# Limiting how many indirect row scatters the GpSimd queue keeps outstanding in the expert-row dispatch

A Trainium2 kernel in raw Bass, reviewed for correctness before it was run.

## The reference

~~~python
import numpy as np
import jax
import jax.numpy as jnp
def _softmax(x, axis=-1):
    return jax.nn.softmax(x, axis=axis)
def _gelu(x):
    return jax.nn.gelu(x, approximate=True)
def _silu(x):
    return jax.nn.silu(x)
def _sigmoid(x):
    return jax.nn.sigmoid(x)
def _layernorm(x, axis=-1, eps=1e-05):
    m = jnp.mean(x, axis=axis, keepdims=True)
    v = jnp.var(x, axis=axis, keepdims=True)
    return (x - m) / jnp.sqrt(v + eps)
def _scatter_add(tgt, idx, src, axis=0):
    return tgt.at[idx].add(src)
def _segment_sum(src, seg, n):
    return jax.ops.segment_sum(src, seg, n)
kernel_name = 'mk_metaformer_d1_conv_nchw256_r4_fcadaa'
def setup_inputs(seed: int=0):
    np.random.seed(seed)
    _w = jnp.asarray
    def _rec_inputs():
        import jax
        import jax.numpy as jnp
        _gk = jax.random.key(seed)
        x = -0.0003929 + 0.9999 * jax.random.normal(jax.random.fold_in(_gk, 1), (64, 64, 16, 16), jnp.float32)
        return x
    x = _rec_inputs()
    def _L0_conv_setup():
        import jax, jax.numpy as jnp
        import numpy as np
        A_BIT = 4
        W_BIT = 4
        EPS = 1e-05
        def _ste_round(x, n):
            return x + jax.lax.stop_gradient(jnp.round(x * n) / n - x)
        def quant_act(x):
            n = float(2 ** A_BIT - 1)
            return _ste_round(jnp.clip(x, 0.0, 1.0), n)
        def quant_weight(w):
            n = float(2 ** W_BIT - 1)
            t = jnp.tanh(w)
            t = t / (2.0 * jnp.max(jnp.abs(t))) + 0.5
            return 2.0 * _ste_round(t, n) - 1.0
        def batchnorm(x, gamma, beta):
            mean = jnp.mean(x, axis=(0, 2, 3), keepdims=True)
            var = jnp.var(x, axis=(0, 2, 3), keepdims=True)
            xn = (x - mean) * jax.lax.rsqrt(var + EPS)
            return xn * gamma[None, :, None, None] + beta[None, :, None, None]
        def conv3x3(x, w):
            return jax.lax.conv_general_dilated(x, w, window_strides=(1, 1), padding=((1, 1), (1, 1)), dimension_numbers=('NCHW', 'OIHW', 'NCHW'))
        key = jax.random.key(seed)
        kx, kw1, kw2 = jax.random.split(key, 3)
        N, C, H, W = (64, 64, 16, 16)
        fan = C * 9
        inp = {'x': jax.random.normal(kx, (N, C, H, W), dtype=jnp.float32), 'gamma1': jnp.ones((C,), jnp.float32), 'beta1': jnp.zeros((C,), jnp.float32), 'w1': jax.random.normal(kw1, (C, C, 3, 3), jnp.float32) / np.sqrt(fan), 'gamma2': jnp.ones((C,), jnp.float32), 'beta2': jnp.zeros((C,), jnp.float32), 'w2': jax.random.normal(kw2, (C, C, 3, 3), jnp.float32) / np.sqrt(fan), 'pat': jnp.array([[0, 1, 0], [1, 1, 1], [0, 1, 0]], dtype=jnp.int32)}
        return inp
    _L0_conv_all = _L0_conv_setup()
    _L0_conv_in = {k: v for k, v in _L0_conv_all.items() if k in ('gamma1', 'beta1', 'w1', 'gamma2', 'beta2', 'w2', 'pat')}
    del _L0_conv_all
    def _L0_ffn_setup():
        import jax, jax.numpy as jnp
        import numpy as np
        N_EXPERTS = 8
        TOP_K = 2
        key = jax.random.key(seed)
        ks = jax.random.split(key, 5)
        B, T, C, E, H = (8, 512, 64, 8, 682)
        scale = 1.0 / np.sqrt(C)
        return {'x': jax.random.normal(ks[0], (B, T, C), dtype=jnp.float32), 'router_w': jax.random.normal(ks[1], (E, C), dtype=jnp.float32) * scale, 'w1': jax.random.normal(ks[2], (E, H, C), dtype=jnp.float32) * scale, 'w2': jax.random.normal(ks[3], (E, C, H), dtype=jnp.float32) * (1.0 / np.sqrt(H)), 'w3': jax.random.normal(ks[4], (E, H, C), dtype=jnp.float32) * scale}
    _L0_ffn_all = _L0_ffn_setup()
    _L0_ffn_in = {k: v for k, v in _L0_ffn_all.items() if k in ('router_w', 'w1', 'w2', 'w3')}
    del _L0_ffn_all
    return {'x': x, 'L0_conv_gamma1': _L0_conv_in['gamma1'], 'L0_conv_beta1': _L0_conv_in['beta1'], 'L0_conv_w1': _L0_conv_in['w1'], 'L0_conv_gamma2': _L0_conv_in['gamma2'], 'L0_conv_beta2': _L0_conv_in['beta2'], 'L0_conv_w2': _L0_conv_in['w2'], 'L0_conv_pat': _L0_conv_in['pat'], 'L0_ffn_router_w': _L0_ffn_in['router_w'], 'L0_ffn_w1': _L0_ffn_in['w1'], 'L0_ffn_w2': _L0_ffn_in['w2'], 'L0_ffn_w3': _L0_ffn_in['w3']}
def reference(x, L0_conv_gamma1, L0_conv_beta1, L0_conv_w1, L0_conv_gamma2, L0_conv_beta2, L0_conv_w2, L0_conv_pat, L0_ffn_router_w, L0_ffn_w1, L0_ffn_w2, L0_ffn_w3):
    import jax
    import jax.numpy as jnp
    def _L0_conv_ref(x, gamma1, beta1, w1, gamma2, beta2, w2, pat):
        import jax, jax.numpy as jnp
        import numpy as np
        A_BIT = 4
        W_BIT = 4
        EPS = 1e-05
        def _ste_round(x, n):
            return x + jax.lax.stop_gradient(jnp.round(x * n) / n - x)
        def quant_act(x):
            n = float(2 ** A_BIT - 1)
            return _ste_round(jnp.clip(x, 0.0, 1.0), n)
        def quant_weight(w):
            n = float(2 ** W_BIT - 1)
            t = jnp.tanh(w)
            t = t / (2.0 * jnp.max(jnp.abs(t))) + 0.5
            return 2.0 * _ste_round(t, n) - 1.0
        def batchnorm(x, gamma, beta):
            mean = jnp.mean(x, axis=(0, 2, 3), keepdims=True)
            var = jnp.var(x, axis=(0, 2, 3), keepdims=True)
            xn = (x - mean) * jax.lax.rsqrt(var + EPS)
            return xn * gamma[None, :, None, None] + beta[None, :, None, None]
        def conv3x3(x, w):
            return jax.lax.conv_general_dilated(x, w, window_strides=(1, 1), padding=((1, 1), (1, 1)), dimension_numbers=('NCHW', 'OIHW', 'NCHW'))
        m = pat.astype(jnp.float32)
        out = conv3x3(quant_act(batchnorm(x, gamma1, beta1)), quant_weight(w1) * m)
        out = conv3x3(quant_act(batchnorm(out, gamma2, beta2)), quant_weight(w2) * m)
        return out + x
    def _L0_ffn_ref(x, router_w, w1, w2, w3):
        import jax, jax.numpy as jnp
        import numpy as np
        N_EXPERTS = 8
        TOP_K = 2
        B, T, C = x.shape
        flat = x.reshape(-1, C)
        logits = flat @ router_w.T
        probs = jax.nn.softmax(logits, axis=-1)
        topk_probs, topk_idx = jax.lax.top_k(probs, TOP_K)
        topk_probs = topk_probs / (jnp.sum(topk_probs, axis=-1, keepdims=True) + 1e-09)
        onehot = jax.nn.one_hot(topk_idx, N_EXPERTS, dtype=flat.dtype)
        gates = jnp.einsum('nk,nke->ne', topk_probs, onehot)
        h1 = jnp.einsum('nc,ehc->neh', flat, w1)
        h3 = jnp.einsum('nc,ehc->neh', flat, w3)
        h = jax.nn.silu(h1) * h3
        y = jnp.einsum('neh,ech->nec', h, w2)
        out = jnp.einsum('ne,nec->nc', gates, y)
        return out.reshape(B, T, C)
    def _gn(v, G=32, eps=1e-05):
        B_, C_, H_, W_ = v.shape
        g = v.reshape(B_, G, C_ // G, H_, W_)
        m = jnp.mean(g, axis=(2, 3, 4), keepdims=True)
        s = jnp.var(g, axis=(2, 3, 4), keepdims=True)
        return ((g - m) / jnp.sqrt(s + eps)).reshape(v.shape)
    def _ln_c(v, eps=1e-06):
        m = jnp.mean(v, axis=1, keepdims=True)
        s = jnp.var(v, axis=1, keepdims=True)
        return (v - m) / jnp.sqrt(s + eps)
    def _ln_t(v, eps=1e-05):
        m = jnp.mean(v, axis=-1, keepdims=True)
        s = jnp.var(v, axis=-1, keepdims=True)
        return (v - m) / jnp.sqrt(s + eps)
    def _to_tokens(v):
        B_, C_, H_, W_ = v.shape
        return v.reshape(B_, C_, H_ * W_).transpose(0, 2, 1)
    def _from_tokens(t, like):
        B_, C_, H_, W_ = like.shape
        return t.transpose(0, 2, 1).reshape(B_, C_, H_, W_)
    x = x + _L0_conv_ref(_ln_c(x), L0_conv_gamma1, L0_conv_beta1, L0_conv_w1, L0_conv_gamma2, L0_conv_beta2, L0_conv_w2, L0_conv_pat)
    t = _to_tokens(x)
    t = t + _L0_ffn_ref(_ln_t(t), L0_ffn_router_w, L0_ffn_w1, L0_ffn_w2, L0_ffn_w3)
    x = _from_tokens(t, x)
    return x
_drawn_inputs = setup_inputs
def setup_inputs(seed=0):
    import zlib
    import numpy as np
    out = dict(_drawn_inputs(seed))
    spreads = {'L0_conv_gamma1': (1.0, 0.2),
     'L0_conv_beta1': (0.0, 0.1),
     'L0_conv_gamma2': (1.0, 0.2),
     'L0_conv_beta2': (0.0, 0.1)}
    factors = {}
    for name, (base, spread) in spreads.items():
        noise = np.random.default_rng([zlib.crc32(name.encode()), seed]).standard_normal(out[name].shape)
        drawn = base * np.exp(spread * noise) if base else spread * noise
        out[name] = jnp.asarray(drawn.astype(out[name].dtype))
    for name, factor in factors.items():
        out[name] = (out[name] * factor).astype(out[name].dtype)
    return out
~~~

## The kernel before

This version passed the check below.

Parts that the change does not touch are left out, as marked.

~~~python
from contextlib import ExitStack
import concourse.bass as bass
from concourse import mybir
ALU = mybir.AluOpType
ACT = mybir.ActivationFunctionType
AX = mybir.AxisListType
F32 = mybir.dt.float32
F32R = mybir.dt.float32r
BF16 = mybir.dt.bfloat16
I32 = mybir.dt.int32
ROUND = 1.5 * 2.0 ** 23
LEVELS = 15.0
NOT_CHOSEN = -1e30
def conv_moe_kernel(nc, x, gamma1, beta1, w1, gamma2, beta2, w2, pat, router_w, ew1, ew2, ew3, out):
    N, C, H, W = x.shape
    E, HID, _ = ew1.shape
    HW = H * W
    HALF = N // 2
    S = 512
    IMG = S // HW
    NS = HALF * HW // S
    G = S // 128
    GH = 2 * G
    NP = NS // 2
    GP = 2 * GH
    TOK = N * HW
    TAPS = 9
    ROW = C + 2
    T = 512
    TH = T // 2
    REG = TOK + T
    DUMMY = E * REG
    SNAPS = tuple(range(4, NS + 1))
    FULL = [(2 * TOK * n // NS - E * (T - 1)) // T // 4 * 4 for n in SNAPS]
    ROWS_AHEAD, ROWS_PER_TILE = 100, 3.8
    RING = 8
    NF = FULL[-1]
    NH = ((2 * TOK - NF * T) // TH + E - 1 + 1) // 2 * 2
    NT = NF + NH // 2
    HT = HID // 128
    HR = HID - HT * 128
    KT = HT + 1
    WST = (2 * HT + 1) * 128
    LV = len(SNAPS)
    TAIL3 = 64
    assert NS == 16 and C == 64 and E == 8 and KT == 6 and HR <= 64 and NT % 4 == 0
    xv = x.rearrange("(h p i) c a b -> h p c i (a b)", h=2, i=2 * IMG)
    outv = out.rearrange("(h p i) c a b -> h p c i (a b)", h=2, i=2 * IMG)
    xs = nc.dram_tensor("expert_rows", [E * REG + TH, ROW], F32).ap()
    yout = nc.dram_tensor("result_rows", [2 * TOK, C], F32).ap()
    wsc = nc.dram_tensor("expert_w13", [E * 128, WST], F32).ap()
    w2sc = nc.dram_tensor("expert_w2", [E * 128, KT * C], F32).ap()
    with ExitStack() as ctx:
        def sb(name, shape, dt=F32):
            return ctx.enter_context(nc.sbuf_tensor(name, shape, dt))
        def sem(name):
            return ctx.enter_context(nc.semaphore(name))
        bank = [ctx.enter_context(nc.psum_tensor(f"bank{i}", [128, 512], F32)) for i in range(8)]
        ident = sb("ident", [128, 128])
        same_half = sb("same_half", [128, 128])
        pair = sb("pair", [128, 128])
        half_col = sb("half_col", [128, 2])
        fold = sb("fold", [128, C])
        before = sb("before", [128, 128], BF16)
        ident_bf = sb("ident_bf", [128, 128], BF16)
        ones_bf = sb("ones_bf", [128, 128], BF16)
        centre = sb("centre_half", [128, 128])
        first_pref = sb("first_pref", [128, GP, E])
        expert_no = sb("expert_no", [128, LV, E])
        region = sb("region", [128, LV, E])
        tile_no = sb("tile_no", [128, 1])
        token0 = sb("token0", [128, GP])
        pad_rows = sb("pad_rows", [128, 2, ROW])
        silu_first = sb("silu_first", [128, 1])
        xb = sb("x_all", [128, NS * S])
        yb = sb("y_and_rows", [128, NS * GH * ROW])
        rows_all = yb[:, :].rearrange("p (s g r) -> p s g r", s=NS, g=GH)
        cb = sb("conv1_all", [128, NS * S])
        gb = sb("gamma_beta", [128, 4])
        bn = sb("bn_stats", [128, 2, NS, 6])
        mv = sb("bn_mean_var", [128, 2, 2])
        mv2 = sb("bn_moments", [128, 2, 2])
        bt = sb("bn_tmp", [128, 2, 4])
        aff = sb("bn_affine", [128, 2, 2])
        wc = sb("conv_w", [C, 2, C * TAPS])
        wmax = sb("conv_w_max", [C, 2])
        wmax_row = sb("conv_w_max_row", [2, 1])
        wmax_spread = sb("conv_w_max_spread", [2, C])
        wrec = sb("conv_w_rec", [C, 2])
        patf = sb("pat_f", [C, TAPS])
        pati = sb("pat_i", [C, TAPS], I32)
        wdup = sb("conv_w_dup", [C, 2, TAPS, 2, C], BF16)
        wblk = sb("conv_w_blocks", [128, 2, TAPS, 128], BF16)
        qt = [sb(f"quant_tmp{u}", [128, S]) for u in range(2)]
        qpad = [sb(f"quant_padded{u}", [128, IMG, H + 2, W + 2], BF16) for u in range(2)]
        sq = sb("squares", [128, 2, S])
        wide = sb("rstd_wide", [128, GP, C])
        st = sb("stats", [128, 4, GP])
        x1 = [sb(f"x1_{u}", [128, S]) for u in range(2)]
        slot_f = sb("slot_f", [128, 2, GP])
        slot_all = sb("slot_all", [128, NS, 2 * GH], I32)
        token = sb("token_no", [128, GP])
        rw = sb("router_rows", [E, C])
        rwm = sb("router_mean", [E, 1])
        rwc = sb("router_centred", [E, 2, C])
        rwt = sb("router_T", [128, 2 * E])
        lg = sb("logits", [128, NS, GH, E])
        top2 = sb("second_minus_first", [128, NS, GH])
        ra = sb("route_a", [128, GP, E])
        rb = sb("route_b", [128, GP, E])
        rk = sb("route_slots", [128, 2, GP, E])
        m1 = sb("route_max", [128, GP])
        mm = sb("route_pref", [128, GP])
        oh = sb("one_hot", [128, 2, GP, E])
        chosen = sb("chosen", [128, GP + 1, E], BF16)
        pos = sb("positions", [128, GP + 1, E])
        base = sb("base", [128, E])
        bases = sb("base_by_stripe", [128, NS, E])
        counts = bases[:, SNAPS[0] - 1:NS, :]
        gate = sb("gates", [128, 2, NS, GH])
        gsum = sb("gate_sum", [128, NS, GH])
        tm = sb("tile_map_work", [128, 8, LV, E])
        run = sb("tile_map_sums", [128, 2, 2 * LV * E])
        th = sb("half_map_work", [128, 6, E])
        tcol = sb("tile_map_col", [128, 5])
        twide = sb("tile_map_wide", [128, 2, 128])
        expert_of = sb("tile_expert", [128, 2, 128])
        tmap = sb("tile_map", [1, 4, 128], I32)
        ends = sb("region_ends", [1, E], I32)
        wr = sb("w13_rows", [128, 2, HT, C])
        wt = sb("w13_tail", [128, C])
        wr2 = sb("w2_rows", [C, HID])
        wsp = sb("w13_split", [128, 2 * HT + 1, 2, C], F32R)
        wstk = sb("w13_stacked", [128, WST], F32R)
        w2s = sb("w2_stacked", [128, KT, C])
        wbuf = [[sb(f"w13_{u}", [128, WST], F32R)[:, :] for u in range(2)]]
        w2buf = [[sb(f"w2_{u}", [128, KT, C])[:, :, :] for u in range(2)]]
        wbuf.append([wsp[:, :, :, :].rearrange("p t d c -> p (t d c)"), wstk[:, :]])
        w2buf.append([yb[:, u * KT * C:(u + 1) * KT * C].rearrange("p (k c) -> p k c", k=KT) for u in range(2)])
        free = [0]
        def carve(*shape):
            n = 1
            for d in shape:
                n *= d
            v = cb[:, free[0]:free[0] + n]
            free[0] += n
            assert free[0] <= NS * S
            if len(shape) == 1:
                return v
            names = "abc"[:len(shape)]
            return v.rearrange(f"p ({' '.join(names)}) -> p {' '.join(names)}",
                               **{names[i]: shape[i] for i in range(1, len(shape))})
        xrow = [carve(4, ROW) for u in range(2)]
        hl = [carve(4, 2, C) for u in range(2)]
        sbuf = [carve(T) for u in range(3)]
        hbuf = [carve(T) for k in range(HT)] + [wide[:].rearrange("p g c -> p (g c)")[:, 0:T]]
        second = [carve(4) for u in range(2)]
        ysb = [carve(T) for u in range(2)]
        yrow = [carve(4, C) for v in range(4)]
        yrow += [sq[:, :, :].rearrange("p u (v g c) -> p (u v) g c", v=2, g=4)[:, v] for v in range(4)]
        dest_all = sb("dest_all", [128, NT, 4], I32)
        xT = [[sb(f"xT_{p}_{u}", [128, T], F32R) for u in range(2)] for p in ("hi_lo", "lo_hi")]
        yk = [[t[:, p * GP * C:(p + 1) * GP * C] for p in range(NP)] for t in (yb, cb)]
        x_in = [sem(f"x_in{u}") for u in range(2)]
        small_in = sem("small_in")
        gb_in = sem("gamma_beta_in")
        const_p = sem("const_pool")
        const_v = sem("const_vector")
        zero_p = sem("zeroed_pool")
        p_step = sem("pool_step")
        v_step = sem("vector_step")
        cen_rdy = sem("centred_ready")
        sq_rdy = sem("squares_ready")
        var_rdy = sem("var_ready")
        sd_rdy = sem("sd_ready")
        rstd_rdy = sem("rstd_ready")
        bc_rdy = sem("rstd_spread_ready")
        y_rdy = sem("y_ready")
        x_res = sem("x_plus_y_done")
        th_rdy = sem("tanh_ready")
        wm_rdy = sem("wmax_ready")
        wmt_rdy = sem("wmax_turned")
        wmr_rdy = sem("wmax_row_ready")
        wma_rdy = sem("wmax_all_ready")
        wrec_rdy = sem("wmax_reciprocal_ready")
        wmask_rdy = sem("conv_w_masked")
        wq_rdy = sem("conv_w_levels")
        wT_rdy = sem("conv_w_turned")
        wb_rdy = sem("conv_w_blocks_ready")
        agg_rdy = sem("moments_ready")
        pr_rdy = sem("moments_paired")
        bsd_rdy = sem("bn_sd_ready")
        bva_rdy = sem("bn_var_ready")
        aff_rdy = sem("affine_ready")
        y_cen = sem("centred_copied")
        st_rdy = sem("norm_stats_ready")
        q_rdy = sem("quant_affine_ready")
        qp_rdy = sem("quant_padded_ready")
        cv_rdy = sem("conv_ready")
        c1_rdy = sem("conv1_copied")
        x1_rdy = sem("x1_ready")
        x1_kept = sem("x1_kept")
        rT_rdy = sem("rows_turned")
        lg_rdy = sem("logits_ready")
        rn_rdy = sem("rows_normed")
        rs_rdy = sem("row_squares_ready")
        rsd_rdy = sem("row_sd_ready")
        ch_rdy = sem("chosen_ready")
        pos_rdy = sem("positions_ready")
        slot_rdy = sem("slots_ready")
        scat = [sem(f"row_scatter{u}") for u in range(2)]
        rr_rdy = sem("router_rows_centred")
        rT2 = sem("router_turned")
        rwt_rdy = sem("router_T_ready")
        w_in = sem("w13_in")
        w2_in = sem("w2_in")
        w_zero = sem("w_zeroed")
# ... lines 218 to 282 left out
                for v in range(4):
                    tile(4 * four + v, v, (0, 0, 0))
            tile(NF - 4, 0, (0, 0, 0))
            tile(NF - 3, 1, (0, 0, 0))
            tile(NF - 2, 2, (0, 0, 1))
            tile(NF - 1, 3, (0, 1, 1))
            with eng.Fori(NF // 4, NT // 4 - 1) as four:
                for v in range(4):
                    tile(4 * four + v, v, (1, 1, 1))
            tile(NT - 4, 0, (1, 1, 1))
            tile(NT - 3, 1, (1, 1, 1))
            tile(NT - 2, 2, (1, 1, 1), last=2)
            tile(NT - 1, 3, (1, 1, 1), last=1)
        conv_ps = [bank[0], bank[1]]
        w_bf = [bank[6 + k][:, 128:512].bitcast(BF16)[:, 0:TAPS * C] for k in range(2)]
        h1_ps, h3_ps, y_ps = bank[0:3], bank[3:6], bank[6]
        turn_ps = bank[7]
        def w_bank(b):
            return bank[6 + b % 2]
        cen_ps, bc_ps, var_ps = [bank[0:2], bank[2:4]], bank[4:6], bank[6:8]
        wmt_ps, wma_ps = bank[5][0:2, 0:C], bank[5][0:C, C:C + 2]
        sqs = [sq[:, :, :], cb[:, 0:2 * S].rearrange("p (u n) -> p u n", u=2)]
        rT_ps, lg_ps, pos_ps = bank[2:4], bank[4][:, 0:GP * E], bank[5][:, 0:(GP + 1) * E]
        fin_ps = [bank[0:2], bank[2:4]]
        def gate_of(k, p):
            return gate[:, k, 2 * p:2 * p + 2, :].rearrange("p a g -> p (a g)").unsqueeze(2).broadcast_to([128, GP, C])
        NSMALL = 2 + 1 + 1
        block = ctx.enter_context(nc.Block())
        @block.sync
        def _(sp):
            for p in range(NP):
                if p >= 2:
                    sp.wait_ge(x_in[p % 2], 32 * (p // 2))
                for h in range(2):
                    sp.dma_start(xb[64 * h:64 * h + 64, 2 * S * p:2 * S * (p + 1)]
                                 .rearrange("c (i p) -> c i p", i=2 * IMG), xv[h, p]).then_inc(x_in[p % 2], 16)
                if p == 1:
                    for k, w in enumerate((w1, w2)):
                        sp.dma_start(wc[:, k, :], w.rearrange("o i a b -> o (i a b)")).then_inc(small_in, 16)
                    sp.dma_start(pati[:], pat.rearrange("a b -> (a b)").partition_broadcast(C)).then_inc(small_in, 16)
                    sp.dma_start(rw[:], router_w).then_inc(small_in, 16)
            for k, v in enumerate((gamma1, beta1, gamma2, beta2)):
                for h in range(2):
                    sp.dma_start(gb[64 * h:64 * h + 64, k:k + 1],
                                 v.rearrange("(c a) -> c a", a=1)).then_inc(gb_in, 16)
            sp.wait_ge(const_v, 1)
            sp.dma_start(xs[DUMMY:DUMMY + TH, :].rearrange("(p g) c -> p g c", g=2),
                         pad_rows[:]).then_inc(dummy_out, 16)
            sp.wait_ge(w_zero, 1)
            def weights_in(e):
                for k, w in enumerate((ew1, ew3)):
                    we = w.rearrange("e h c -> e (h c)")
                    sp.dma_start(wr[:, k, :, :].rearrange("p t c -> p (t c)"),
                                 we[bass.ds(e, 1), 0:HT * 128 * C].rearrange("a (p n) -> (a p) n", p=128)
                                 ).then_inc(w_in, 16)
                    sp.dma_start(wt[TAIL3 * k:TAIL3 * k + HR, :],
                                 we[bass.ds(e, 1), HT * 128 * C:HID * C].rearrange("a (p n) -> (a p) n", p=HR)
                                 ).then_inc(w_in, 16)
            def weights2_in(e):
                sp.dma_start(wr2[:], ew2[bass.ds(e, 1), :, :].rearrange("a c h -> (a c) h")).then_inc(w2_in, 16)
            def weights_out(e):
                sp.dma_start(wsc[bass.ds(e * 128, 128), :], wstk[:].bitcast(F32)).then_inc(w_out, 16)
                sp.dma_start(w2sc[bass.ds(e * 128, 128), :], w2s[:].rearrange("p k c -> p (k c)")).then_inc(w_out, 16)
            weights_in(0)
            weights2_in(0)
            with sp.Fori(0, E - 1) as e:
                sp.wait_ge(ws_rdy, 2 * e + 2)
                weights_in(e + 1)
                sp.wait_ge(wt_sb, 4 * e + 4)
                weights2_in(e + 1)
                weights_out(e)
            sp.wait_ge(wt_sb, 4 * E)
            weights_out(E - 1)
            sp.wait_ge(dummy_out, 16)
            sp.wait_ge(tmap_rdy, 1)
            sp.wait_ge(w_out, 32 * E)
            def scattered(stripes):
                for u in range(2):
                    sp.wait_ge(scat[u], 16 * 2 * GH * ((stripes + 1 - u) // 2))
            def load_rows(j, u, two=0):
                sp.wait_ge(split_rdy, j + 1)
                n = T >> two
                for i in range(1 + two):
                    at = tmap[0:1, two, bass.ds(2 * j - 2 * NF + i if two else j, 1)]
                    src = sp.value_load(at, min_val=0, max_val=DUMMY if two else DUMMY - T)
                    sp.dma_start(xrow[u][:, 2 * i:2 * i + n // 128, :],
                                 xs[bass.ds(src, n), :].rearrange("(p g) c -> p g c", g=n // 128)
                                 ).then_inc(xr_in[i][u], 16)
            def load_weights(j, u, two=0, first=False):
                for i in range(1 + two):
                    at = tmap[0:1, 2 + two, bass.ds(2 * j - 2 * NF + i if two else j, 1)]
                    exp = sp.value_load(at, min_val=0, max_val=(E - 1) * 128)
                    if not first and i == 0:
                        sp.wait_ge(h1_rdy, KT * j - KT)
                    sp.dma_start(wbuf[i][u].bitcast(F32), wsc[bass.ds(exp, 128), :]).then_inc(wt_in[i][u], 16)
                    if not first and i == 0:
                        sp.wait_ge(w2_rdy, KT // 2 * j - KT // 2 + 2)
                    sp.dma_start(w2buf[i][u].rearrange("p k c -> p (k c)"), w2sc[bass.ds(exp, 128), :]
                                 ).then_inc(wt_in[i][u], 16)
            def pad(e):
                end = sp.value_load(ends[0:1, e:e + 1], min_val=0, max_val=DUMMY - TH)
                sp.dma_start(xs[bass.ds(end, TH), :].rearrange("(p g) c -> p g c", g=2), pad_rows[:]).then_inc(pad_out, 16)
            scattered(SNAPS[0])
            for u in range(2):
                load_rows(u, u)
                load_weights(u, u, first=True)
            for j in range(2, NF):
                if j in FULL:
                    scattered(SNAPS[FULL.index(j) + 1])
                load_rows(j, j % 2)
                load_weights(j, j % 2)
                if j == 2:
                    sp.wait_ge(ends_rdy, 1)
                if j - 2 < E:
                    pad(j - 2)
            sp.wait_ge(tmap_rdy, 2)
            sp.wait_ge(pad_out, 16 * E)
            with sp.Fori(NF // 2, NT // 2) as pair_:
                j = 2 * pair_
                for u in range(2):
                    load_rows(j + u, u, two=1)
                    load_weights(j + u, u, two=1)
            for v in range(4):
                sp.wait_ge(y_out[v], 64 * (NT // 4))
            for p in range(NP):
                for k in range(2):
                    sp.dma_start(yk[k][p].rearrange("q (i n) -> q i n", i=2),
                                 yout[p * 4 * S + k * TOK:(p + 1) * 4 * S + k * TOK, :]
                                 .rearrange("(i q g) c -> q i (g c)", i=2, g=GH)).then_inc(yk_in[p], 16)
            for p in range(NP):
                sp.wait_ge(o_rdy, 2 * p + 6)
                for h in range(2):
                    sp.dma_start(outv[h, p], xb[64 * h:64 * h + 64, 2 * S * p:2 * S * (p + 1)]
                                 .rearrange("c (i p) -> c i p", i=2 * IMG)).then_inc(o_out, 16)
            sp.wait_ge(o_out, 32 * NP)
        @block.gpsimd
        def _(pool):
            def made(ins, n=[0]):
                n[0] += 1
                ins.then_inc(p_step, 1)
                pool.wait_ge(p_step, n[0])
            made(nc.gpsimd.memset(ident[:], 0.0))
            made(nc.gpsimd.affine_select(out=ident[:], in_=ident[:], compare_op=ALU.not_equal, fill=1.0,
                                         base=0, pattern=[[-1, 128]], channel_multiplier=1))
            made(nc.gpsimd.tensor_copy(ident_bf[:], ident[:]))
            made(nc.gpsimd.memset(before[:], 1.0))
            made(nc.gpsimd.affine_select(out=before[:], in_=before[:], compare_op=ALU.is_gt, fill=0.0,
                                         base=0, pattern=[[1, 128]], channel_multiplier=-1))
            iota = lambda t, pattern, base, cm: made(nc.gpsimd.iota(t, pattern=pattern, base=base,
                   channel_multiplier=cm, allow_small_or_imprecise_dtypes=True))
            iota(first_pref[:], [[0, GP], [-1, E]], E, 0)
            iota(expert_no[:], [[0, LV], [1, E]], 0, 0)
            iota(region[:], [[0, LV], [1, E]], 0, 0)
            iota(tile_no[:], [[0, 1]], 0, 1)
            iota(token0[:], [[2 * S, 2], [1, GH]], 0, GH)
            made(nc.gpsimd.memset(ones_bf[:], 1.0))
            pool.sem_inc(const_p, 1)
            for t in (chosen, rwt, wblk, *qpad):
                ins = nc.gpsimd.memset(t[:], 0.0)
            ins.then_inc(zero_p, 1)
            pool.wait_ge(small_in, 16 * NSMALL)
            made(nc.gpsimd.tensor_copy(patf[:], pati[:]))
            def residual(s):
                pool.wait_ge(y_rdy, s + 2)
                nc.gpsimd.dma_start(stripe(xb, s), stripe(yb, s), accum_op=ALU.add).then_inc(x_res, 16)
            for s in range(4):
                residual(s)
            pool.wait_ge(wq_rdy, 4)
            wv = wc[:].rearrange("o k (i t) -> o (k i) t", t=TAPS)
            nc.gpsimd.tensor_tensor(wv, wv, patf[:].unsqueeze(1).broadcast_to([C, 2 * C, TAPS]),
                                    ALU.mult).then_inc(wmask_rdy, 1)
            for s in range(4, NS):
                residual(s)
            def scatter_row(i):
                s, k, g = i // (2 * GH), i % (2 * GH) // GH, i % GH
                u = s % 2
                if i % (2 * GH) == 0:
                    wait_apart(pool, slot_rdy, s + 1)
                    if s >= 2:
                        wait_apart(pool, scat[u], (s - u) * 128)
                nc.gpsimd.indirect_dma_start(
                    xs, bass.IndirectOffsetOnAxis(ap=slot_all[:, s, k * GH + g:k * GH + g + 1], axis=0),
                    rows_all[:, s, g, :], None).then_inc(scat[u], 16)
            def scatter_y(j, v):
                wait_apart(pool, yr_sb, j + 3)
                if j >= 4:
                    wait_apart(pool, y_out[v], 64 * (j // 4))
                for g in range(4):
                    nc.gpsimd.indirect_dma_start(
                        yout, bass.IndirectOffsetOnAxis(ap=dest_all[:, j, g:g + 1], axis=0),
                        yrow[j % RING][:, g, :], None, bounds_check=2 * TOK - 1, oob_is_err=False
                    ).then_inc(y_out[v], 16)
            done = 0
            for j in range(NT):
                upto = min(int(ROWS_AHEAD + ROWS_PER_TILE * j), 2 * GH * NS)
                while done < upto:
                    scatter_row(done)
                    done += 1
                scatter_y(j, j % 4)
            assert done == 2 * GH * NS
            pool.wait_ge(gate_rdy, 1)
            for p in range(NP):
                pool.wait_ge(yk_in[p], 32)
                y = yk[1][p].rearrange("p (g c) -> p g c", g=GP)
                nc.gpsimd.tensor_tensor(y, y, gate_of(1, p), ALU.mult).then_inc(g2_rdy, 1)
        @block.scalar
        def _(act):
            act.sem_inc(c1_rdy, 2)
            act.sem_inc(x1_kept, 2)
            act.sem_inc(y_sb, 1)
            act.wait_ge(small_in, 16 * NSMALL)
            nc.scalar.activation(wc[:], wc[:], ACT.Tanh).then_inc(th_rdy, 1)
            def square(p):
                v = p % 2
                for u in range(2):
                    s = 2 * p + u
                    act.wait_ge(cen_rdy, s + 1)
                    if u == 0:
                        act.wait_ge(var_rdy, p)
                    nc.scalar.activation(sqs[v][:, u, :], cen_ps[v][u][:], ACT.Square).then_inc(sq_rdy, 1)
                    nc.scalar.activation(stripe(yb, s), cen_ps[v][u][:], ACT.Copy).then_inc(y_cen, 1)
            def sd(p):
                act.wait_ge(sd_rdy, 2 * p + 1)
                nc.scalar.activation(st[:, 1, :], st[:, 0, :], ACT.Sqrt).then_inc(sd_rdy, 1)
            def levels(n):
                if n == 0:
                    act.wait_ge(wrec_rdy, 1)
                    for k in range(2):
                        ins = nc.scalar.activation(wc[:, k, :], wc[:, k, :], ACT.Copy, bias=0.5, scale=wrec[:, k:k + 1])
                elif n == 1:
                    act.wait_ge(wq_rdy, 1)
                    ins = nc.scalar.activation(wc[:], wc[:], ACT.Copy, bias=ROUND, scale=LEVELS)
                elif n == 2:
                    act.wait_ge(wq_rdy, 2)
                    ins = nc.scalar.activation(wc[:], wc[:], ACT.Copy, bias=-ROUND)
                elif n == 3:
                    act.wait_ge(wq_rdy, 3)
                    ins = nc.scalar.activation(wc[:], wc[:], ACT.Copy, bias=-LEVELS, scale=2.0)
                else:
                    k = n - 4
                    act.wait_ge(wmask_rdy, 1)
                    for d in range(2):
                        ins = nc.scalar.activation(wdup[:, k, :, d, :],
                                                   wc[:, k, :].rearrange("o (i t) -> o t i", t=TAPS), ACT.Copy)
                ins.then_inc(wq_rdy, 1)
            def blocks(k):
                act.wait_ge(wT_rdy, k + 1)
                turned = w_bf[k].rearrange("p (t c) -> p t c", t=TAPS)
                nc.scalar.activation(wblk[0:64, k, :, 0:64], turned[0:64], ACT.Copy)
                nc.scalar.activation(wblk[64:128, k, :, 64:128], turned[64:128], ACT.Copy).then_inc(wb_rdy, 1)
            square(0)
            square(1)
            for p in range(NP):
                sd(p)
                if p + 2 < NP:
                    square(p + 2)
                if p < 6:
                    levels(p)
            act.wait_ge(zero_p, 1)
            blocks(0)
            blocks(1)
            def affine(l, s, u):
                act.wait_ge(qp_rdy, s + l * NS + 1)
                nc.scalar.activation(qt[u][:], stripe(cb if l else yb, s), ACT.Relu,
                                     bias=aff[:, l, 1:2], scale=aff[:, l, 0:1]).then_inc(q_rdy, 1)
            def keep_conv1(s, u):
                act.wait_ge(cv_rdy, s + 3)
                nc.scalar.activation(stripe(cb, s), conv_ps[u][:], ACT.Copy).then_inc(c1_rdy, 1)
            act.wait_ge(bva_rdy, 1)
            nc.scalar.activation(bt[:, 0, 1:2], bt[:, 0, 0:1], ACT.Sqrt).then_inc(bsd_rdy, 1)
            act.wait_ge(aff_rdy, 1)
            pipelined(act, lambda s, u: affine(0, s, u), keep_conv1, NS)
            act.wait_ge(bva_rdy, 2)
            nc.scalar.activation(bt[:, 1, 1:2], bt[:, 1, 0:1], ACT.Sqrt).then_inc(bsd_rdy, 1)
            act.wait_ge(aff_rdy, 2)
            def squares(p):
                for u in range(2):
                    s = 2 * p + u
                    act.wait_ge(x1_rdy, s + 3)
                    nc.scalar.activation(stripe(xb, s), x1[u][:], ACT.Copy).then_inc(x1_kept, 1)
                for u in range(2):
                    act.wait_ge(rT_rdy, 2 * p + u + 1)
                    nc.scalar.activation(sq[:, u, :], rT_ps[u][:], ACT.Square).then_inc(rs_rdy, 1)
            def route(p, first=False, last=0):
                act.wait_ge(rsd_rdy, 2 * p + 1)
                nc.scalar.activation(st[:, 1, :], st[:, 0, :], ACT.Sqrt).then_inc(rsd_rdy, 1)
                if not last:
                    for u in range(2):
                        affine(1, 2 * p + 4 + u, u)
                if not first:
                    wait_apart(act, w_out, 32 * p)
                for b in range(3):
                    n = min(512, WST - 512 * b)
                    act.wait_ge(wt_ps, 4 * p + b + 1)
                    nc.scalar.activation(wstk[:, 512 * b:512 * b + n], w_bank(b)[:, 0:n],
                                         ACT.Copy).then_inc(wt_sb, 1)
                act.wait_ge(wt_ps, 4 * p + 4)
                nc.scalar.activation(w2s[:, 0:HT, :].rearrange("p k c -> p (k c)"), w_bank(3)[:, 0:HT * C],
                                     ACT.Copy)
                nc.scalar.activation(w2s[0:HR, HT, :], w_bank(3)[0:HR, HT * C:KT * C],
                                     ACT.Copy).then_inc(wt_sb, 1)
                if last != 1:
                    squares(p + 1)
            for s in range(4):
                affine(1, s, s % 2)
            squares(0)
            pairs(act, route)
            act.wait_ge(ex_go, 1)
            nc.scalar.activation(lg[:], lg[:], ACT.Exp).then_inc(ex_rdy, 1)
            nc.scalar.activation(top2[:], top2[:], ACT.Exp).then_inc(ex_rdy, 1)
            nc.scalar.activation(silu_first[:], half_col[:, 0:1], ACT.Silu)
            def silu(j, k):
                m = 128 if k < HT else HR
                act.wait_ge(h1_rdy, KT * j + k + 1)
                nc.scalar.activation(sbuf[k % 3][0:m, :], h1_ps[k % 3][0:m, :], ACT.Silu).then_inc(silu_rdy, 1)
            def copy_xT(j, u):
                act.wait_ge(xt_rdy, j + 1)
                nc.scalar.activation(xT[0][u][:], turn_ps[:], ACT.Copy)
                nc.scalar.activation(xT[1][u][0:C, :], turn_ps[C:2 * C, :], ACT.Copy)
                nc.scalar.activation(xT[1][u][C:2 * C, :], turn_ps[0:C, :], ACT.Copy).then_inc(xt_sb, 1)
            def copy_y(j, u):
                act.wait_ge(w2_rdy, KT // 2 * j + KT // 2 + 2)
                act.wait_ge(ro_rdy, j + 1)
                nc.scalar.activation(ysb[u], y_ps[:], ACT.Copy).then_inc(y_sb, 1)
            def tile(j, v, two, first=False, last=0):
                u = v % 2
                if not first:
                    copy_y(j - 1, 1 - u)
                for k in range(KT):
                    silu(j, k)
                if last != 1:
                    copy_xT(j + 1, 1 - u)
            copy_xT(0, 0)
            tiles(act, tile)
            copy_y(NT - 1, 1)
            act.wait_ge(gate_rdy, 1)
            for p in range(NP):
                act.wait_ge(yk_in[p], 32)
                y = yk[0][p].rearrange("p (g c) -> p g c", g=GP)
                for g in range(GP):
                    ins = nc.scalar.activation(y[:, g, :], y[:, g, :], ACT.Copy,
                                               scale=gate[:, 0, 2 * p + g // GH, g % GH:g % GH + 1])
                ins.then_inc(g0_rdy, 1)
        @block.vector
        def _(dve):
            class Chain:
                base = 0
                def begin(self, n=0, per=0):
                    self.at, self.k, self.per = n, 0, per
                    return self
                def __call__(self, ins, *between):
                    self.k += 1
                    ins.then_inc(self.sem, 1)
                    for work in between:
                        work()
                    dve.wait_ge(self.sem, self.base + self.at * self.per + self.k)
                def end(self):
                    assert self.k == self.per, self.k
            def chain(name):
                c = Chain()
                c.sem = sem(name)
                return c
            V = nc.vector
# ... lines 646 to 789 left out
            def route(p, first=False, last=0):
# ... lines 791 to 808 left out
                def norm_rows(u):
                    def work():
                        rows_s = rows_all[:, bass.ds(2 * p + u, 1)].rearrange("p a g r -> p (a g) r")
                        ins = V.tensor_tensor(rows_s[:, :, 0:C], rT_ps[u][:].rearrange("p (g c) -> p g c", c=C),
                                              wideof(st[:, 2, GH * u:GH * u + GH], C), ALU.mult)
                        if u == 1:
                            ins.then_inc(rn_rdy, 1)
# ... lines 816 to 849 left out
                c(V.tensor_tensor(rk[:], oh[:], pos[:, 0:GP, :].unsqueeze(1).broadcast_to([128, 2, GP, E]), ALU.mult),
                  lambda: V.tensor_copy(base[:], pos[:, GP, :]),
                  lambda: V.tensor_copy(bases[:, bass.ds(2 * p, 2)], pos[:, GH:GP + 1:GH, :]))
                c(V.tensor_reduce(slot_f[:], rk[:], AX.X, ALU.add))
                V.tensor_copy(slot_all[:, bass.ds(2 * p, 2)].rearrange("p i (k g) -> p k i g", k=2),
# ... lines 855 to 874 left out
            Z = LV * E
# ... lines 876 to 1199 left out
_INS = ['x', 'L0_conv_gamma1', 'L0_conv_beta1', 'L0_conv_w1', 'L0_conv_gamma2', 'L0_conv_beta2', 'L0_conv_w2',
        'L0_conv_pat', 'L0_ffn_router_w', 'L0_ffn_w1', 'L0_ffn_w2', 'L0_ffn_w3']
def kernel(**inputs):
# ... lines 1203 to 1208 left out
    for name in _INS:
        a = np.ascontiguousarray(inputs[name])
        arrays[f"in_{name}"] = a
        args.append(nc.dram_tensor(f"in_{name}", a.shape, mb.dt.from_np(a.dtype), kind="ExternalInput").ap())
    shape = inputs['x'].shape
    args.append(nc.dram_tensor("out_0", shape, mb.dt.from_np(np.dtype("float32")), kind="ExternalOutput").ap())
# ... lines 1215 to 1218 left out
~~~

## The change

The dispatch sends each stripe's normalised rows to their expert regions with sixteen indirect DMAs from GpSimd, formerly issued with no wait on `scat[u]` between them. The change adds `IN_FLIGHT = 2`: from the third scatter of a stripe on, GpSimd first waits until all but one of that stripe's earlier scatters have been counted on `scat[u]`. This bounds outstanding descriptor work on the software DMA queue. The addresses, the data and the totals that later consumers wait for stay the same.

~~~diff
--- before.py
+++ after.py
@@ -33,8 +33,9 @@
     SNAPS = tuple(range(4, NS + 1))
     FULL = [(2 * TOK * n // NS - E * (T - 1)) // T // 4 * 4 for n in SNAPS]
     ROWS_AHEAD, ROWS_PER_TILE = 100, 3.8
     RING = 8
+    IN_FLIGHT = 2
     NF = FULL[-1]
     NH = ((2 * TOK - NF * T) // TH + E - 1 + 1) // 2 * 2
     NT = NF + NH // 2
     HT = HID // 128
@@ -459,8 +460,10 @@
                 if i % (2 * GH) == 0:
                     wait_apart(pool, slot_rdy, s + 1)
                     if s >= 2:
                         wait_apart(pool, scat[u], (s - u) * 128)
+                elif i % (2 * GH) >= IN_FLIGHT:
+                    wait_apart(pool, scat[u], (s - u) * 128 + 16 * (i % (2 * GH) - IN_FLIGHT + 1))
                 nc.gpsimd.indirect_dma_start(
                     xs, bass.IndirectOffsetOnAxis(ap=slot_all[:, s, k * GH + g:k * GH + g + 1], axis=0),
                     rows_all[:, s, g, :], None).then_inc(scat[u], 16)
             def scatter_y(j, v):
~~~

## The check

The check is the build for the chip, then a run in the instruction-level simulator with its race detector on. The run must end, and the outputs must be finite and agree with the reference within bounds. The ways it can end:

A. it passes
B. a data race: two accesses to the same memory (SBUF, PSUM or DRAM) that nothing orders, a PSUM bank conflict among them
C. a semaphore race: a wait that different increments can meet, or an increment or clear that is not ordered with a wait and can change what the wait sees
D. deadlock or hang: instructions wait on each other for ever, whether the build finds the cycle, the simulator stops, or the run times out
E. NaN or inf turns up in an output or on the way
F. wrong values: finite, but they differ from the reference by more than the check allows
G. a read of memory that was never written or still holds another tile's data, or an access out of bounds
H. the build refuses the kernel: no space, an operand or instruction that the hardware rules do not allow, or a check of the builder such as low-precision accumulation
I. the chip stops the program with an error

## The review, before the run

**Counts.** S = 512 gives G = 4 and GH = 8, so a stripe has 2·GH = 16 scatters. Each adds 16, so a stripe adds 256 to `scat[s % 2]`. The base `(s - u) * 128` equals 256 for each earlier stripe of that parity, which is correct. For row r = i % 16, the new wait is base + 16·(r − 1), and r scatters of the stripe have been issued by then, worth 16·r. Every target is reachable: r = 2 waits for base + 16 of 32 issued, and r = 15 waits for base + 224 of 240. The DMAs finish without further help from GpSimd, so no deadlock arises here. The largest total is 8·256 = 2048, as before.

**What meets the wait (least trusted place).** Take s = 0, r = 2. Rows 0 and 1 are both in flight on `scat[0]`, and the wait asks for 16. Row 0's sixteen increments can meet it, or row 1's sixteen, or a mixture of both.

Nothing orders the two DMAs. They are separate `indirect_dma_start` calls, and no wait stands between them because r = 1 fails `>= IN_FLIGHT`. At r = 3 the wait asks for 32 while 48 are pending, with the same ambiguity. This repeats 14 times per stripe over 16 stripes, 224 waits in all.

The Trainium skill's DMA page (DMA: Bandwidth & Descriptors) says that each participating engine posts its own +1. It also says that two in-flight DMAs sharing a semaphore can fill a count before the earlier one has landed, and that sharing a queue does not order completion.

**How the old code avoided this.** The existing `if s >= 2: wait_apart(pool, scat[u], (s - u) * 128)` guards no buffer. `slot_all[:, s, ...]` and `rows_all[:, s, ...]` are private to each stripe. The wait serves to have every issued increment on that semaphore counted before new ones start.

The x loads do the same with `sp.wait_ge(x_in[p % 2], 32 * (p // 2))`, although each p has its own slice of `xb`. `yk_in[p]` goes further with one semaphore per p. Each of these visible waits asks for the full issued total of its semaphore. The new wait is the first visible DMA wait on GpSimd to ask for less than that. A detector that checks which increments can satisfy a wait should reject it, even though the wait is only a throttle. With `IN_FLIGHT = 1` it would ask for all 16·r and be unambiguous.

**SP's consumer.** `scattered` waits for `16 * 2 * GH * ((stripes + 1 - u) // 2)`, which is whole stripes only. The next stripe of that parity still starts behind its full-count wait, so this stays unambiguous.

**Data.** No bytes or addresses change. `xs` rows go to slots as before, and `load_rows` is still gated by `scattered` and `split_rdy`. The new waits delay scatters but remove no ordering, so no new memory race, unwritten read or NaN appears.

**Throttle strength.** Each parity has its own semaphore, so the tail of stripe s − 1 can overlap stripe s. The true bound is about four in flight, which is harmless.

**Build.** `wait_apart` was already called on GpSimd with plain integers on this semaphore. No tile, bank or operand changes. The loop is unrolled in Python, so all new values are constants.

**Other GpSimd work.** `scatter_y` keeps its `yr_sb` and `y_out[v]` waits in the same program order. The extra stalls depend only on scatters already issued.

**Remaining doubt.** If the simulator treated DMAs of one GpSimd queue as finishing in order, the wait would be unambiguous and the kernel would pass. The full-count waits elsewhere argue against that.

Chances: A 11%, B 2%, C 83%, D 2%, E 0%, F 1%, G 0%, H 1%, I 0%.

Forecast: C

## The result

The version failed with a semaphore race.

~~~text
SemaphoreRace: Pool (I-2639) waits for semaphore $148 row_scatter0 >= 16, which can be met by Pool (I-2634) (incremented it to 16) and also by Pool (I-2637) (incremented it to 32): on hardware the wait may pass after either.
~~~

## The repair

A later version passed the same check. Against the failing version:

~~~diff
--- before.py
+++ after.py
@@ -28,19 +28,18 @@
     ROW = C + 2
     T = 512
     TH = T // 2
     REG = TOK + T
     DUMMY = E * REG
     SNAPS = tuple(range(4, NS + 1))
     FULL = [(2 * TOK * n // NS - E * (T - 1)) // T // 4 * 4 for n in SNAPS]
     ROWS_AHEAD, ROWS_PER_TILE = 100, 3.8
     RING = 8
-    IN_FLIGHT = 2
     NF = FULL[-1]
     NH = ((2 * TOK - NF * T) // TH + E - 1 + 1) // 2 * 2
     NT = NF + NH // 2
     HT = HID // 128
     HR = HID - HT * 128
     KT = HT + 1
     WST = (2 * HT + 1) * 128
     LV = len(SNAPS)
     TAIL3 = 64
@@ -353,19 +352,19 @@
                 weights2_in(e + 1)
                 weights_out(e)
             sp.wait_ge(wt_sb, 4 * E)
             weights_out(E - 1)
             sp.wait_ge(dummy_out, 16)
             sp.wait_ge(tmap_rdy, 1)
             sp.wait_ge(w_out, 32 * E)
             def scattered(stripes):
                 for u in range(2):
-                    sp.wait_ge(scat[u], 16 * 2 * GH * ((stripes + 1 - u) // 2))
+                    sp.wait_ge(scat[u], 16 * GH * stripes)
             def load_rows(j, u, two=0):
                 sp.wait_ge(split_rdy, j + 1)
                 n = T >> two
                 for i in range(1 + two):
                     at = tmap[0:1, two, bass.ds(2 * j - 2 * NF + i if two else j, 1)]
                     src = sp.value_load(at, min_val=0, max_val=DUMMY if two else DUMMY - T)
                     sp.dma_start(xrow[u][:, 2 * i:2 * i + n // 128, :],
                                  xs[bass.ds(src, n), :].rearrange("(p g) c -> p g c", g=n // 128)
                                  ).then_inc(xr_in[i][u], 16)
@@ -450,28 +449,25 @@
                 residual(s)
             pool.wait_ge(wq_rdy, 4)
             wv = wc[:].rearrange("o k (i t) -> o (k i) t", t=TAPS)
             nc.gpsimd.tensor_tensor(wv, wv, patf[:].unsqueeze(1).broadcast_to([C, 2 * C, TAPS]),
                                     ALU.mult).then_inc(wmask_rdy, 1)
             for s in range(4, NS):
                 residual(s)
             def scatter_row(i):
                 s, k, g = i // (2 * GH), i % (2 * GH) // GH, i % GH
-                u = s % 2
                 if i % (2 * GH) == 0:
                     wait_apart(pool, slot_rdy, s + 1)
-                    if s >= 2:
-                        wait_apart(pool, scat[u], (s - u) * 128)
-                elif i % (2 * GH) >= IN_FLIGHT:
-                    wait_apart(pool, scat[u], (s - u) * 128 + 16 * (i % (2 * GH) - IN_FLIGHT + 1))
+                if i >= 2:
+                    wait_apart(pool, scat[i % 2], 16 * (i // 2))
                 nc.gpsimd.indirect_dma_start(
                     xs, bass.IndirectOffsetOnAxis(ap=slot_all[:, s, k * GH + g:k * GH + g + 1], axis=0),
-                    rows_all[:, s, g, :], None).then_inc(scat[u], 16)
+                    rows_all[:, s, g, :], None).then_inc(scat[i % 2], 16)
             def scatter_y(j, v):
                 wait_apart(pool, yr_sb, j + 3)
                 if j >= 4:
                     wait_apart(pool, y_out[v], 64 * (j // 4))
                 for g in range(4):
                     nc.gpsimd.indirect_dma_start(
                         yout, bass.IndirectOffsetOnAxis(ap=dest_all[:, j, g:g + 1], axis=0),
                         yrow[j % RING][:, g, :], None, bounds_check=2 * TOK - 1, oob_is_err=False
                     ).then_inc(y_out[v], 16)
~~~

## Which parts matter

Each of these was run through the same check:

- only the part of the repair at lines 362 to 362 (from `sp.wait_ge(scat[u], 16 * 2 * GH * ((stripes + 1 - u) // 2))`) of the failing version: failed with a semaphore race, as before
- only the part of the repair at lines 459 to 468 (from `u = s % 2`) of the failing version: passed the check

## Why

**The fault.** A stripe has 2·GH = 16 scatters, and all of them add 16 to one semaphore through `.then_inc(scat[u], 16)`. The new branch begins at `elif i % (2 * GH) >= IN_FLIGHT:`, so rows 0 and 1 of a stripe go out with no wait on `scat[u]` between them. Before row 2 of stripe 0, GpSimd asks for `(s - u) * 128 + 16 * (i % (2 * GH) - IN_FLIGHT + 1)` = 0 + 16·(2 − 2 + 1) = 16, while 32 is pending.

In the Pool code a target of 16 on `row_scatter0` arises only there. The base is 0 only for s = 0 on that semaphore, and only row 2 adds exactly 16 to it. So the waiter in the message stands before row 2's scatter. I-2634 and I-2637 are rows 0 and 1, the only scatters issued on `scat[0]` by then.

The run happened to see row 0 bring the count to 16 and row 1 bring it to 32. Nothing orders the two, so either may meet the wait. By the same arithmetic each later wait in the branch asks for 16·(r − 1) above the base while 16·r is pending. The tool reports only the first.

**What removes it.** The repair alternates semaphores by row with `.then_inc(scat[i % 2], 16)`. It also waits `wait_apart(pool, scat[i % 2], 16 * (i // 2))` before every row from i = 2 on. Exactly i // 2 earlier rows have that parity, so each wait asks for everything issued on its semaphore. At most one scatter per semaphore is then open, and the wait means that row i − 2 has landed.

This is a cure and not only a way to quiet the checker: two in flight becomes a true bound. It also makes the old stripe-boundary wait for `(s - u) * 128` needless. The run with only this part (lines 459 to 468) passed.

**What does not decide it.** Line 362 alone still failed, since it leaves the Pool waits as they were. Removing `IN_FLIGHT` is tidying; the passing part left the constant in place.

**Why the scatter part passes with the old SP wait.** Under the new layout each semaphore gains 128 per stripe, so the exact target is `16 * GH * stripes`. For an even stripe count the old formula gives the same number.

For 5 stripes it gives 768 on `scat[0]` and 512 on `scat[1]`, where 640 is due on each. The 512 alone would be too early. But 768 means that even row 94 has landed. GpSimd issued row 94 after row 93, and row 93 only after odd rows up to 91 had landed. Stripe 4, the fifth, ends at row 79, so the data is there. The same offsets hold for every odd count.

Line 362 therefore makes the wait exact and self-sufficient, where the old one waited up to a stripe too long. This chain is worked out from the code; the runs show only that the part passes.

**Not settled.** The body of `wait_apart` is left out. No run shows what the extra SP delay costs, or whether `IN_FLIGHT = 1` would pass. That value would ask for all 16·r issued (not run).

## On a chip

The wait can really pass early on a chip: the Trainium skill's DMA page says each engine posts its own +1, so 16 can be a mixture from rows 0 and 1, and the tool says that on hardware the wait may pass after either increment. In this code the wait guards no buffer, and `load_rows` stays behind whole-stripe counts, so by the code the outputs should not change and only the throttle would be looser than intended. No chip run is shown.

## The review in hindsight

The review was right about the letter and the place. The deciding step was comparing the count asked for with the count issued: "Rows 0 and 1 are both in flight on `scat[0]`, and the wait asks for 16." It then noted that the older waits it cited ask for the full issued total, and it did not excuse the new wait for being only a throttle.

One statement is flawed, with no effect on the forecast: "The true bound is about four in flight, which is harmless." That takes each 16 counted as one finished scatter, which the review had just shown to be unjustified. With rows 0 and 1 each half counted, row 2 starts while both are open, so three scatters of one stripe are unfinished. If a single engine lags, it can owe one increment for every scatter of the stripe while the count still passes each wait. The code bounds outstanding increments, at most 32 per semaphore just after an issue, and does not hold outstanding scatters to two.

## What to carry to other kernels

When a change adds a throttle on DMAs, compare each wait's target with the total already issued on that semaphore. If the target is smaller and no full-count wait stands between those DMAs, increments of several unordered DMAs can meet it, even when the wait protects no data. To keep N in flight, rotate N semaphores and wait for each one's full issued total before using it again. Then recompute every other consumer's target for the new layout, since a stale one may hold only through an ordering chain elsewhere.
